# A change to a kernel

A Trainium2 kernel in raw Bass for eight cores. Each change is traced through the code before it is run; then its result is given, and at the end why.

## The inputs

From the reference program:

~~~python
kernel_name = 'mk_recurrent_d1_jaxref_1024_fedc25'
def setup_inputs(seed: int = 0):
    np.random.seed(seed)
    _w = jnp.asarray
    def _L0_attn_setup():
        import jax, jax.numpy as jnp
        import numpy as np
        DIM = 1024
        HEADS = 16
        HIDDEN = 2048
        EPS = 1e-06
        def _rmsnorm(x, scale):
            norm = jnp.linalg.norm(x, axis=-1, keepdims=True)
            return x * (scale * (x.shape[-1] ** 0.5 + EPS) / norm)
        key = jax.random.key(seed)
        ks = jax.random.split(key, 8)
        B, N, C = (4, 4096, DIM)
        s = 0.02
        return {'x': jax.random.normal(ks[0], (B, N, C), dtype=jnp.float32), 'scale1': jnp.ones((C,), jnp.float32), 'scale2': jnp.ones((C,), jnp.float32), 'gamma': jnp.ones((C,), jnp.float32), 'qkv_w': jax.random.normal(ks[1], (3 * C, C), jnp.float32) * s, 'proj_w': jax.random.normal(ks[2], (C, C), jnp.float32) * s, 'proj_b': jnp.zeros((C,), jnp.float32), 'conv1_w': jax.random.normal(ks[3], (HIDDEN, C), jnp.float32) * s, 'conv1_b': jnp.zeros((HIDDEN,), jnp.float32), 'conv2_w': jax.random.normal(ks[4], (C, HIDDEN), jnp.float32) * s, 'conv2_b': jnp.zeros((C,), jnp.float32)}
    _L0_attn_in = _L0_attn_setup()
    def _L0_ffn_setup():
        import jax, jax.numpy as jnp
        import numpy as np
        BLOCK = 16
        _GRID = jnp.array([0.0, 0.5, 1.0, 1.5, 2.0, 3.0, 4.0, 6.0], dtype=jnp.float32)
        _MID = jnp.array([0.25, 0.75, 1.25, 1.75, 2.5, 3.5, 5.0], dtype=jnp.float32)
        def fp4_quant_dequant(x):
            shape = x.shape
            xb = x.reshape(shape[:-1] + (shape[-1] // BLOCK, BLOCK))
            scale = jnp.max(jnp.abs(xb), axis=-1, keepdims=True) / 6.0
            scale = jnp.maximum(scale, jnp.float32(1e-12))
            xn = xb / scale
            idx = jnp.searchsorted(_MID, jnp.abs(xn))
            q = _GRID[idx] * jnp.sign(xn) * scale
            return q.reshape(shape)
        def fp4_linear(x, w):
            xq = fp4_quant_dequant(x)
            wq = fp4_quant_dequant(w)
            return jnp.einsum('bsk,nk->bsn', xq, wq)
        key = jax.random.key(seed)
        k1, k2, k3, k4 = jax.random.split(key, 4)
        H, I = (1024, 2816)
        x = jax.random.normal(k1, (4, 4096, H), dtype=jnp.float32)
        w_gate = jax.random.normal(k2, (I, H), dtype=jnp.float32) * 0.02
        w_up = jax.random.normal(k3, (I, H), dtype=jnp.float32) * 0.02
        w_down = jax.random.normal(k4, (H, I), dtype=jnp.float32) * 0.02
        return {'x': x, 'w_gate': w_gate, 'w_up': w_up, 'w_down': w_down}
    _L0_ffn_in = _L0_ffn_setup()
    _d = {
        "L0_attn_x": _L0_attn_in["x"],
        "L0_attn_scale1": _L0_attn_in["scale1"],
        "L0_attn_scale2": _L0_attn_in["scale2"],
        "L0_attn_gamma": _L0_attn_in["gamma"],
        "L0_attn_qkv_w": _L0_attn_in["qkv_w"],
        "L0_attn_proj_w": _L0_attn_in["proj_w"],
        "L0_attn_proj_b": _L0_attn_in["proj_b"],
        "L0_attn_conv1_w": _L0_attn_in["conv1_w"],
        "L0_attn_conv1_b": _L0_attn_in["conv1_b"],
        "L0_attn_conv2_w": _L0_attn_in["conv2_w"],
        "L0_attn_conv2_b": _L0_attn_in["conv2_b"],
        "L0_ffn_w_gate": _L0_ffn_in["w_gate"],
        "L0_ffn_w_up": _L0_ffn_in["w_up"],
        "L0_ffn_w_down": _L0_ffn_in["w_down"],
    }
    _x0 = _d["L0_attn_x"]
    _d["L0_attn_x"] = jax.random.normal(jax.random.fold_in(jax.random.key(seed), 1), (16, 2048, 1024), dtype=_x0.dtype)
    del _x0
    return _d
~~~

## The kernel

This version passes the check below. Parts that the changes do not touch are left out, as marked.

~~~python
import numpy as np
import concourse.bass as bass
import concourse.mybir as mybir
from concourse.bass_utils import run_bass_kernel_spmd
from concourse.alu_op_type import AluOpType as op
from contextlib import ExitStack
F32 = mybir.dt.float32
BF16 = mybir.dt.bfloat16
AF = mybir.ActivationFunctionType
AX = mybir.AxisListType.X
P = 128
NT = 32
NS = 8
D = 1024
HID = 2048
IFF = 2816
C32 = float(np.float32(np.float64(1024.0) ** 0.5 + 1e-6))
BASE = 16512
NXE = 22
GB = [(0, 512), (512, 512), (1024, 512), (1536, 512), (2048, 512), (2560, 256)]
TIE = float(np.float32(1.0 - 2.0 ** -22))
BIG = float(2.0 ** 22)
FLOOR = float(1.25 * 2.0 ** 22)
ENG_SEM = {"v": "V", "sc": "SC", "pe": "PE", "gp": "GP"}
class Sched:
    def __init__(self):
        self.ops = {k: [] for k in ("sy", "gp", "v", "sc", "pe")}
        self.cnt = {}
        self.ev = {}
        self.seen = {k: {} for k in self.ops}
    def add(self, eng, fn, waits=(), inc=None, ev=None):
        wl = []
        for item in waits:
            if item is None:
                continue
            sem, val = self.ev[item]
            if self.seen[eng].get(sem, 0) < val:
                self.seen[eng][sem] = val
                wl.append((sem, val))
        if ev is not None and inc is None:
            inc = ENG_SEM[eng]
        amt = 0
        if inc is not None:
            amt = 1 if inc in ("V", "SC", "PE", "GP") else 16
            self.cnt[inc] = self.cnt.get(inc, 0) + amt
        self.ops[eng].append((fn, wl, inc, amt))
        if ev is not None:
            self.ev[ev] = (inc, self.cnt[inc])
    def opt(self, name):
        return name if name in self.ev else None
def build():
    S = Sched()
    opt = S.opt
    nc = bass.Bass("TRN2", target_bir_lowering=False)
    g = {}
    for nm, shp in [("x", [NT * P, D]), ("qkvT", [8, P, 3 * D]), ("projT", [8, P, D]),
# ... lines 57 to 60 left out
        g[nm] = nc.dram_tensor(nm, shp, F32, kind="ExternalInput").ap()
    g["out"] = nc.dram_tensor("out", [NT * P, D], F32, kind="ExternalOutput").ap()
    for nm, shp in [("wqg_h", [IFF, D]), ("wqu_h", [IFF, D]), ("wqd_h", [D, IFF]),
                    ("phi_h", [NS, P, 8, 512]), ("s_h", [NT * P, D]), ("xq_h", [NT * P, D])]:
        g[nm] = nc.dram_tensor(nm, shp, BF16, kind="Internal").ap()
    with ExitStack() as es:
        ec = es.enter_context
        PS = ec(nc.psum_tensor("PS", [P, 4096], F32))
        def bank(i, n=512):
            return PS[:, 512 * i:512 * i + n]
        def at(nm, shp, dt, off):
            return nc.alloc_sbuf_tensor_at(nm, shp, dt, offset=BASE + off)
        pos = [0]
        def keep(nm, shp, dt):
            size = int(np.prod(shp[1:])) * (4 if dt == F32 else 2)
            t = at(nm, shp, dt, pos[0])
            pos[0] += (size + 31) // 32 * 32
            return t
        kvbd = [keep("kvbd%d" % i, [P, 8 * 130], BF16) for i in range(2)]
        q_am = [keep("q_am%d" % i, [P, 64], F32) for i in range(2)]
# ... lines 81 to 100 left out
        QZ = W3 + 32768
        WK = QZ + 49152
        assert WK + 74592 <= 229368 - BASE, WK + 74592
        projT = at("projT_s", [P, 8, D], BF16, W1)
        c1T = at("c1T_s", [P, 8, HID], BF16, W2)
        c2T = at("c2T_s", [P, 16, D], BF16, W3)
        qkvT = at("qkvT_s", [P, 8, 3 * D], BF16, QZ)
        stg = [at("stg%d" % i, [P, D], F32, W2 + 4096 * i) for i in range(8)]
        xf = [at("xf%d" % i, [P, D], F32, WK + 4096 * i) for i in range(3)]
        gam = [at("gam%d" % i, [P, D], BF16, WK + 12288 + 2048 * i) for i in range(2)]
        ob = [at("ob%d" % i, [P, D], BF16, WK + 16384 + 2048 * i) for i in range(2)]
        gm = at("gm", [P, D], F32, WK + 20480)
        gc2 = gm
        xa = [at("xa%d" % i, [P, D], F32, WK + 24576 + 4096 * i) for i in range(2)]
        xn1 = [at("xn1_%d" % i, [P, D], BF16, WK + 32768 + 2048 * i) for i in range(2)]
        xn1T = at("xn1T", [P, 8, 8, P], BF16, WK + 36864)
        kphi = [at("kphi%d" % i, [P, D], BF16, WK + 53248 + 2048 * i) for i in range(2)]
        vext = [at("vext%d" % i, [P, 16, 65], BF16, WK + 57344 + 2080 * i) for i in range(2)]
        sq = at("sq", [P, 512], F32, WK + 61504)
        pq = [at("pq%d" % i, [P, 512], BF16, WK + 63552 + 1024 * i) for i in range(2)]
        wst = [at("wst%d" % i, [P, D], F32, WK + 65600 + 4096 * i) for i in range(2)]
        zrow = at("zrow", [1, 390], BF16, WK + 73792)
        gb = at("gb", [P, D], F32, WK + 32768)
        phq = at("phq", [P, 8, 512], BF16, WK + 36864)
        so = [at("so%d" % i, [P, D], BF16, WK + 45056 + 2048 * i) for i in range(2)]
        xc = xa + [at("xa2", [P, D], F32, WK + 49152)]
        atz = [at("atz%d" % i, [P, D], BF16, WK + 53248 + 2048 * i) for i in range(2)]
        xn2 = [at("xn2_%d" % i, [P, D], BF16, WK + 57344 + 2048 * i) for i in range(2)]
        junk = at("junk", [P, D], BF16, WK + 61440 + 64)
        atzT = at("atzT", [P, 4, 8, P], BF16, WK + 65600)
        hdd = at("hdd", [P, 16, 512], BF16, QZ)
        xn2T = at("xn2T", [P, 4, 8, P], BF16, QZ + 16384)
        x2 = [at("x2_%d" % i, [P, D], F32, QZ + 24576 + 4096 * i) for i in range(6)]
        wg = [at("wg%d" % i, [P, 8, GB[i][1]], BF16, o) for i, o in enumerate(
            [W2, W2 + 8192, W1, W1 + 8192, QZ + 16384, QZ + 0])]
        wu = [at("wu%d" % i, [P, 8, GB[i][1]], BF16, o) for i, o in enumerate(
            [W2 + 16384, W2 + 24576, WK + 36864, WK + 65600, QZ + 8192, QZ + 4096])]
        wdA = at("wdA", [P, 16, D], BF16, W3)
        wdB = at("wdB", [P, 6, D], BF16, QZ + 24576)
        xr = [at("xr%d" % i, [P, D], F32, QZ + 36864 + 4096 * i) for i in range(3)]
        hob = ob + [at("ob2", [P, D], BF16, WK + 20480)]
        sg = [at("sg%d" % i, [P, D], F32, WK + 24576 + 4096 * i) for i in range(2)]
        sd = at("sd", [P, D], F32, WK + 32768)
        xqT = [at("xqT%d" % i, [P, 8, P], BF16, o) for i, o in enumerate(
            [WK + 22528, WK + 56320, WK + 58368])]
        hqT = [at("hqT%d" % i, [P, 22, P], BF16, WK + 45056 + 5632 * i) for i in range(2)]
        sl = [at("sl%d" % i, [P, D], BF16, WK + 60416 + 2048 * i) for i in range(2)]
        tasks = []
        def bc(ap, nb):
            return ap.rearrange("p n -> p n ()").broadcast_to([P, nb, 16])
        def blk(ap):
            return ap.rearrange("p (n b) -> p n b", b=16)
        def stage1(k, W, first, src_ev):
            nb = W // 16
# ... lines 155 to 169 left out
            S.add("v", lambda v: v.scalar_tensor_tensor(blk(y), blk(y), TIE, bc(rc, nb),
                                                        op.mult, op.mult),
                  waits=["q_rc%d" % k], ev="q_y%d" % k)
            S.add("sc", lambda s: s.activation(gm_, y, AF.Abs, scale=BIG),
                  waits=["q_y%d" % k, opt("q_out%d" % (k - 2))], ev="q_g%d" % k)
            yield W * 1.06 + 160
# ... lines 176 to 206 left out
            def __init__(self, gen):
                self.gen = gen[1] if gen else iter(())
                self.n = gen[0] if gen else 0
            def step(self):
                return next(self.gen, None)
        def xq_task(t):
            return dict(W=D, src=g["x"][P * t:P * (t + 1), :], tile=t,
                        dst=g["xq_h"][P * t:P * (t + 1), :], done="xq%d" % t)
# ... lines 215 to 227 left out
        def stored(tk):
            def post(k):
                S.add("sy", lambda s: s.dma_start(out=tk["dst"], in_=ob[k % 2][:, 0:tk["W"]]),
                      waits=["q_out%d" % k], inc="OB%d" % (k % 2), ev="q_st%d" % k)
                S.ev[tk["done"]] = S.ev["q_st%d" % k]
            return post
# ... lines 234 to 250 left out
        def stream():
            for k, tk in enumerate(tasks):
                tk["k"] = k
            load_task(tasks[0])
            prev = None
            for i, cur in enumerate(tasks + [None]):
                if i + 1 < len(tasks):
                    load_task(tasks[i + 1])
                progress[0] = i
                for c in both(cur, prev):
                    yield c
                prev = cur
        progress = [0]
        pump_it = [None]
        credit = [0.0]
        def pump(ns):
            if pump_it[0] is None:
                pump_it[0] = stream()
            credit[0] += ns
            while credit[0] > 0:
                c = next(pump_it[0], None)
                if c is None:
                    credit[0] = 0.0
                    return False
                credit[0] -= c
            return True
# ... lines 277 to 290 left out
        def load_x(t):
            S.add("sy", lambda s: s.dma_start(out=xa[t % 2][:], in_=g["x"][P * t:P * (t + 1), :]),
                  waits=[opt("xn1_%d" % (t - 2))], inc="XA%d" % (t % 2), ev="x%d" % t)
# ... lines 294 to 296 left out
        def load_q(n):
            ic, part = qk_order[n]
            S.add("sy", lambda s: s.dma_start(out=stg[n % 8][:],
                                              in_=g["qkvT"][ic, :, D * part:D * (part + 1)]),
                  waits=[opt("qc%d" % (n - 8))], inc="SG%d" % (n % 8), ev="ql%d" % n)
# ... lines 302 to 322 left out
            S.add("gp", lambda p: p.tensor_scalar(vv[b][:, 0:1], var, (32.0 / C32) ** 2, None,
                                                  op.mult),
                  waits=["mv%d" % t, opt("mrs%d" % (t - 2))], ev="vva%d" % t)
            S.add("gp", lambda p: p.tensor_scalar(vv[b][:, 1:2], var, 1e-5, None, op.add),
                  ev="vv%d" % t)
            S.add("gp", lambda p: p.tensor_tensor(vr[b][:], vv[b][:], mhalf[:], op.pow),
                  waits=["vv%d" % t, "mhalf", opt("xn1_%d" % (t - 2))], ev="vr%d" % t)
            S.add("gp", lambda p: p.tensor_scalar(m1_r[:, c:c + 1], mean, vr[b][:, 0:1], -1.0,
                                                  op.mult, op.mult),
                  waits=["vr%d" % t, opt("xn1_%d" % (t - 8))], ev="m1_%d" % t)
            S.add("gp", lambda p: p.tensor_copy(rstd_all[:, t:t + 1], vr[b][:, 1:2]),
                  ev="rstd%d" % t)
            S.add("gp", lambda p: p.tensor_scalar(mrs_all[:, t:t + 1], mean,
                                                  vr[b][:, 1:2], -1.0, op.mult, op.mult),
                  ev="mrs%d" % t)
# ... lines 338 to 363 left out
        def load_w(n):
            if n >= len(wjobs):
                return
            kind, ic, h = wjobs[n]
            src = {"p": "projT", "1": "c1T", "2": "c2T"}[kind]
            S.add("sy", lambda s: s.dma_start(out=wst[n % 2][:],
                                              in_=g[src][ic, :, D * h:D * (h + 1)]),
                  waits=[opt("wc%d" % (n - 2))], inc="WS%d" % (n % 2), ev="wl%d" % n)
        def cast_w(n):
            kind, ic, h = wjobs[n]
            if kind == "1":
                S.add("sc", lambda s: s.activation(c1T[:, ic, D * h:D * (h + 1)], wst[n % 2][:],
                                                   AF.Identity, scale=s2_fm[:, ic:ic + 1]),
                      waits=["wl%d" % n, "qc23", "qc22"], ev="wc%d" % n)
            else:
                dst = projT[:, ic, :] if kind == "p" else c2T[:, ic, :]
                S.add("gp", lambda p: p.tensor_tensor(dst, wst[n % 2][:], gm[:], op.mult),
                      waits=["wl%d" % n, "gm"], ev="wc%d" % n)
        def zero_acc(s):
            for i, w in enumerate((390, 390, 260)):
                S.add("pe", lambda pe, i=i, w=w: pe.matmul(bank(i, w), zrow[0:1, 0:P],
                                                           zrow[0:1, 0:w], start=True, stop=False),
                      waits=["zrow", opt("kvbd%d_5" % (s - 1))])
        def acc(p_):
            return PS[:, 512 * (p_ // 3) + 130 * (p_ % 3):512 * (p_ // 3) + 130 * (p_ % 3) + 130]
        def kv_mm(t):
            b = t % 2
            for p_ in range(8):
                S.add("pe", lambda pe, p_=p_: pe.matmul(
                    acc(p_), kphi[b][:, P * p_:P * (p_ + 1)],
                    vext[b][:].rearrange("p h e -> p (h e)")[:, 130 * p_:130 * (p_ + 1)],
                    start=False, stop=(t % 16 == 15 and p_ in (2, 5, 7))),
                    waits=["kve%d_0" % t, "kve%d_1" % t, "kve%d_2" % t, "kve%d_3" % t,
                           "vones%d" % b],
                    ev="kvm%d" % t if p_ == 7 else None)
# ... lines 399 to 411 left out
        def kv_group(t, gi):
# ... lines 413 to 421 left out
            if gi < 2:
                S.add("sc", lambda s: s.activation(sq[:], bk, AF.Square),
                      waits=["kv%d_%d" % (t, gi), opt("sqfree")], ev="kvr%d" % n)
                S.add("sc", lambda s: s.activation(kphi[b][:, 512 * gi:512 * (gi + 1)], sq[:],
                                                   AF.Exp, scale=-0.5),
                      waits=["kvr%d" % n, opt("kvm%d" % (t - 2))], ev="kve%d_%d" % (t, gi))
                S.ev["sqfree"] = S.ev["kve%d_%d" % (t, gi)]
            else:
                h0 = 8 * (gi - 2)
                S.add("sc", lambda s: s.copy(vext[b][:, h0:h0 + 8, 0:64],
                                             bk.rearrange("p (h e) -> p h e", e=64)),
                      waits=["kv%d_%d" % (t, gi), opt("kvm%d" % (t - 2))],
                      ev="kve%d_%d" % (t, gi))
                S.ev["kvr%d" % n] = S.ev["kve%d_%d" % (t, gi)]
        def q_group(s, qc):
# ... lines 437 to 439 left out
            for ic in range(8):
                S.add("pe", lambda pe, ic=ic: pe.matmul(
                    bk, qkvT[:, ic, P * qc:P * (qc + 1)], xn1T[:, h:h + 4, ic, :],
                    start=(ic == 0), stop=(ic == 7)),
                    waits=["xn1T%d" % (4 * s + 3), "qc%d" % (16 + ic), opt("qr%d" % (n - 2))],
                    ev="q%d_%d" % (s, qc) if ic == 7 else None)
            S.add("sc", lambda sc: sc.activation(sq[:], bk, AF.Square),
                  waits=["q%d_%d" % (s, qc), "sqfree"], ev="qr%d" % n)
            S.add("sc", lambda sc: sc.activation(pq[n % 2][:], sq[:], AF.Exp, scale=-0.5),
                  waits=["qr%d" % n, opt("ps%d" % (n - 2))], ev="qe%d" % n)
            S.ev["sqfree"] = S.ev["qe%d" % n]
            S.add("sc", lambda sc: sc.dma_start(out=g["phi_h"][s, :, qc, :], in_=pq[n % 2][:]),
                  waits=["qe%d" % n], inc="PH%d" % (n % 2), ev="ps%d" % n)
        load_w(0)
        load_w(1)
        nw = 0
        for t in range(NT):
            for gi in range(4):
                kv_group(t, gi)
                if gi == 0 and t + 2 < NT:
                    front(t + 2)
                    if t + 4 < NT:
                        load_x(t + 4)
                pump(1900)
            if t % 16 == 0:
                if t == 16:
# ... lines 466 to 468 left out
            elif t >= 1:
                kv_mm(t - 1)
            pump(800)
            while nw < len(wjobs) and nw < (t + 1) * 1.3:
                cast_w(nw)
                load_w(nw + 2)
                nw += 1
            if t % 4 == 3 and t < NT - 1:
                for qc in range(8):
                    q_group(t // 4, qc)
                    pump(1900)
        XB = [3, 4, 5, 2]
        YB = [(0, 1), (6, 7)]
        ycount = [0]
        def load_phq(s):
            S.add("sy", lambda y: y.dma_start(out=phq[:], in_=g["phi_h"][s]),
                  waits=["ps%d" % (8 * s + 7), "ps%d" % (8 * s + 6), "q6_7",
                         opt("at%d" % (4 * s - 1))],
                  inc="PQ", ev="phq%d" % s)
        def load_xc(t):
            w = [opt("x2r%d" % (t - 3))]
            if t < 3:
                w += ["xn1_31", "xn1_30", "xn1T31", "q7_7" if t == 2 else None]
            S.add("sy", lambda y: y.dma_start(out=xc[t % 3][:], in_=g["x"][P * t:P * (t + 1), :]),
                  waits=w, inc="XC%d" % (t % 3), ev="xc%d" % t)
        def prep_xc(t):
            S.add("sc", lambda s: s.activation(xc[t % 3][:], xc[t % 3][:], AF.Identity,
                                               scale=rstd_all[:, t:t + 1],
                                               bias=mrs_all[:, t:t + 1]),
                  waits=["xc%d" % t, "mrs%d" % t], ev="xcn%d" % t)
            S.add("gp", lambda p: p.tensor_tensor(xc[t % 3][:], xc[t % 3][:], gb[:], op.add),
                  waits=["xcn%d" % t, "gb"], ev="xcg%d" % t)
        def attn(t):
            s, j, b, q = t // 4, t % 4, t % 2, t // 16
            for p_ in range(8):
                o = 512 * XB[p_ // 3] + 130 * (p_ % 3)
                w = ["phq%d" % s, "kvbd%d_5" % q, "kvr127"]
                if p_ == 0:
                    w += [opt("atz%d" % (t - 1)), opt("gel%d_14" % (s - 1)),
                          opt("gel%d_15" % (s - 1))]
                S.add("pe", lambda pe, p_=p_, o=o: pe.matmul(
                    PS[:, o:o + 130], phq[:, p_, P * j:P * (j + 1)],
                    kvbd[q][:, 130 * p_:130 * (p_ + 1)], start=True, stop=True),
                    waits=w, ev="at%d" % t if p_ == 7 else None)
        def attn_z(t):
            j, b, s = t % 4, t % 2, t // 4
            views = []
            for i, n in enumerate((6, 6, 4)):
                v3 = PS[:, 512 * XB[i]:512 * XB[i] + 65 * n].rearrange("p (h c) -> p h c", c=65)
                views.append((6 * i, n, v3))
            for h0, n, v3 in views:
                S.add("v", lambda v, h0=h0, n=n, v3=v3: v.tensor_scalar(
                    den[b][:, h0:h0 + n].rearrange("p h -> p h ()"), v3[:, :, 64:65], 1e-6, None,
                    op.add), waits=["at%d" % t, opt("zz%d" % (t - 2))], ev="den%d_%d" % (t, h0))
            S.add("v", lambda v: v.reciprocal(zz[b][:], den[b][:]),
                  waits=["den%d_12" % t, opt("atz%d" % (t - 2))], ev="zz%d" % t)
            for h0, n, v3 in views:
                S.add("v", lambda v, h0=h0, n=n, v3=v3: v.tensor_tensor(
                    atz[b][:, 64 * h0:64 * (h0 + n)].rearrange("p (h e) -> p h e", e=64),
                    v3[:, :, 0:64],
                    zz[b][:, h0:h0 + n].rearrange("p h -> p h ()").broadcast_to([P, n, 64]),
                    op.mult),
                    waits=["zz%d" % t, opt("atT%d" % (t - 2))],
                    ev="atz%d" % t if h0 == 12 else None)
            S.add("sy", lambda y: y.dma_start_transpose(out=atzT[:, j, :, :], in_=atz[b][:]),
                  waits=["atz%d" % t, opt("pj%d" % (t - 4)), "wc38", "wc39"],
                  inc="AT%d" % b, ev="atT%d" % t)
        def take_y():
            n = ycount[0]
            ycount[0] += 1
            return n, YB[n % 2]
        def proj(t):
            n, (b0, b1) = take_y()
            for hh, bk in enumerate((b0, b1)):
                for ic in range(8):
                    w = ["atT%d" % t, "wc7", opt("yf%d" % (n - 2))]
                    if n < 2:
                        w += ["kvbd1_5", "qr63", "qr62"]
                    S.add("pe", lambda pe, ic=ic, hh=hh, bk=bk: pe.matmul(
                        bank(bk), atzT[:, t % 4, ic, :], projT[:, ic, 512 * hh:512 * (hh + 1)],
                        start=(ic == 0), stop=(ic == 7)),
                        waits=w, ev="pj%d" % t if (ic == 7 and hh == 1) else None)
            x2b = x2[t % 6]
            for hh, bk in enumerate((b0, b1)):
                c = slice(512 * hh, 512 * (hh + 1))
                S.add("v", lambda v, bk=bk, c=c: v.tensor_tensor(x2b[:, c], bank(bk),
                                                                 xc[t % 3][:, c], op.add),
                      waits=["pj%d" % t, "xcg%d" % t, "q7_7", opt("sst%d" % (t - 6)),
                             opt("s%d" % (t - 6))],
                      ev="x2_%d" % t if hh == 1 else None)
            S.ev["yf%d" % n] = S.ev["x2_%d" % t]
            S.ev["x2r%d" % t] = S.ev["x2_%d" % t]
            c8 = t % 8
            b = t % 2
            S.add("sc", lambda s: s.activation(junk[:], x2b[:], AF.Square,
                                               accum_out=ssq_r[:, c8:c8 + 1]),
                  waits=["x2_%d" % t, opt("rs2_%d" % (t - 8))], ev="ssq%d" % t)
            S.add("gp", lambda p: p.tensor_scalar(ssq_r[:, c8:c8 + 1], ssq_r[:, c8:c8 + 1],
                                                  C32 ** -2, None, op.mult),
                  waits=["ssq%d" % t], ev="ssm%d" % t)
            S.add("gp", lambda p: p.tensor_tensor(rs2_r[:, c8:c8 + 1], ssq_r[:, c8:c8 + 1],
                                                  mhalf[:, 0:1], op.pow),
                  waits=["ssm%d" % t, "mhalf", opt("xn2_%d" % (t - 8))], ev="rs2_%d" % t)
            S.add("sc", lambda s: s.activation(xn2[b][:], x2b[:], AF.Identity,
                                               scale=rs2_r[:, c8:c8 + 1]),
                  waits=["rs2_%d" % t, opt("xn2T%d" % (t - 2))], ev="xn2_%d" % t)
            S.add("sy", lambda y: y.dma_start_transpose(out=xn2T[:, t % 4, :, :], in_=xn2[b][:]),
                  waits=["xn2_%d" % t, opt("c1_%d_15" % (t // 4 - 1))],
                  inc="X2%d" % b, ev="xn2T%d" % t)
            S.add("gp", lambda p: p.tensor_tensor(x2b[:], x2b[:], gc2[:], op.add),
                  waits=["xn2_%d" % t, "gc2"], ev="x2c%d" % t)
        def conv1(s, oc):
            bk = bank(XB[oc % 4])
            for ic in range(8):
                w = []
                if ic == 0:
                    w = ["xn2T%d" % (4 * s + i) for i in range(4)] + ["wc23", "wc22"]
                    w += [opt("gel%d_%d" % (s, oc - 4)), opt("gel%d_%d" % (s - 1, oc + 12)),
                          "atz%d" % (4 * s + 3), opt("c2_%d" % (4 * s - 1)), "kvbd1_5"]
                S.add("pe", lambda pe, ic=ic: pe.matmul(
                    bk, c1T[:, ic, P * oc:P * (oc + 1)], xn2T[:, :, ic, :],
                    start=(ic == 0), stop=(ic == 7)),
                    waits=w, ev="c1_%d_%d" % (s, oc) if ic == 7 else None)
            S.add("sc", lambda sc: sc.activation(hdd[:, oc, :], bk, AF.Gelu,
                                                 bias=c1b_fm[:, oc:oc + 1]),
                  waits=["c1_%d_%d" % (s, oc), opt("c2_%d" % (4 * s - 1)), "q7_7"],
                  ev="gel%d_%d" % (s, oc))
        cur_y = {}
        def conv2(t, hh):
            if hh == 0:
                cur_y[t] = take_y()
            n, bks = cur_y[t]
            s = t // 4
            for ic in range(16):
                S.add("pe", lambda pe, ic=ic: pe.matmul(
                    bank(bks[hh]), hdd[:, ic, P * (t % 4):P * (t % 4 + 1)],
                    c2T[:, ic, 512 * hh:512 * (hh + 1)], start=(ic == 0), stop=(ic == 15)),
                    waits=["gel%d_%d" % (s, ic), opt("yf%d" % (n - 2)), "wc39"],
                    ev=("c2_%d" % t if hh else "c2h_%d" % t) if ic == 15 else None)
        def s_out(t):
            n, bks = cur_y[t]
            for hh in range(2):
                c = slice(512 * hh, 512 * (hh + 1))
                S.add("v", lambda v, hh=hh, c=c: v.tensor_tensor(
                    so[t % 2][:, c], bank(bks[hh]), x2[t % 6][:, c], op.add),
                    waits=["c2_%d" % t, "x2c%d" % t, opt("sst%d" % (t - 2)), "q7_7"],
                    ev="s%d" % t if hh == 1 else None)
            S.ev["yf%d" % n] = S.ev["s%d" % t]
            S.add("sy", lambda y: y.dma_start(out=g["s_h"][P * t:P * (t + 1), :],
                                              in_=so[t % 2][:]),
                  waits=["s%d" % t], inc="SO%d" % (t % 2), ev="sst%d" % t)
        kv_mm(31)
        evac(1)
        load_phq(0)
        S.add("sy", lambda y: y.dma_start(out=gb[:], in_=g["projb"].rearrange("d -> () d")
                                          .broadcast_to([P, D])),
              waits=["xn1T31", "xn1T30"], inc="GB", ev="gb_l")
        for j in range(4):
            attn(j)
            attn_z(j)
            q_group(7, 2 * j)
            q_group(7, 2 * j + 1)
            pump(1000)
        S.add("gp", lambda p: p.tensor_tensor(gb[:], gb[:], gm[:], op.mult),
              waits=["gb_l", "wc39"], ev="gb")
        for t in range(3):
            load_xc(t)
        c2b_t = at("c2b_t", [P, D], F32, QZ)
        S.add("sy", lambda y: y.dma_start(out=c2b_t[:], in_=g["c2b"].rearrange("d -> () d")
                                          .broadcast_to([P, D])),
              waits=["q7_7"], inc="GC", ev="c2b_l")
        S.add("gp", lambda p: p.tensor_tensor(gc2[:], c2b_t[:], gm[:], op.mult),
              waits=["c2b_l", "gb"], ev="gc2")
        for t in range(3):
            prep_xc(t)
        for j in range(4):
            proj(j)
            if j == 0:
                load_xc(3)
                prep_xc(3)
            pump(2000)
        load_phq(1)
        FW = []
        def load_wblock(dst, src, r0, nr, waits, ev):
            FW.append(ev)
            S.add("sy", lambda y: y.dma_start_transpose(out=dst, in_=g[src][r0:r0 + nr, :]),
                  waits=waits, inc="F_" + ev, ev=ev)
        def wrows(nm, r0, nr):
            return ["w%s%d" % (nm, r) for r in range(r0 // P, (r0 + nr + P - 1) // P)]
        def gate_block(i, waits):
            r0, nr = GB[i]
            load_wblock(wg[i][:], "wqg_h", r0, nr, wrows("g", r0, nr) + waits, "fg%d" % i)
        def up_block(i, waits):
            r0, nr = GB[i]
            load_wblock(wu[i][:], "wqu_h", r0, nr, wrows("u", r0, nr) + waits, "fu%d" % i)
        for s in range(NS):
            for oc in range(16):
                conv1(s, oc)
                if s + 1 < NS and oc in (3, 6, 9):
                    tt = 4 * (s + 1) + (oc - 3) // 3
                    load_xc(tt)
                    prep_xc(tt)
                pump(1700)
            if s + 1 == NS:
                for i in (0, 1):
                    gate_block(i, ["c1_7_15"])
                for i in (0, 1):
                    up_block(i, ["c1_7_15"])
                gate_block(4, ["c1_7_15"])
            for j in range(4):
                t2 = 4 * (s + 1) + j
                if s + 1 < NS:
                    attn(t2)
                    attn_z(t2)
                conv2(4 * s + j // 2, j % 2)
                if j == 3 or j == 1:
                    s_out(4 * s + j // 2)
                    pump(500)
                else:
                    pump(1500)
            if s + 1 < NS:
                if s + 2 < NS:
                    load_phq(s + 2)
                else:
                    up_block(2, ["at31"])
                for j in range(4):
                    proj(4 * (s + 1) + j)
                    if j == 0:
                        load_xc(4 * (s + 1) + 3)
                        prep_xc(4 * (s + 1) + 3)
                    pump(1900)
                if s + 2 == NS:
                    gate_block(2, ["pj31"])
                    gate_block(3, ["pj31"])
                    up_block(3, ["pj31"])
            for j in (2, 3):
                for hh in range(2):
                    conv2(4 * s + j, hh)
                    pump(2400)
                s_out(4 * s + j)
        up_block(4, ["c2_31"])
        gate_block(5, ["c2_31"])
        up_block(5, ["c2_31"])
        wd_ev = ["wd%d_%d" % (r, ci) for r in range(8) for ci in range(3)]
        done_pump = [False]
        def need_task(name):
            while name not in S.ev:
                if not pump(500):
                    raise RuntimeError(name)
        def load_xqT(t):
            need_task("xq%d" % t)
            S.add("sy", lambda y: y.dma_start_transpose(out=xqT[t % 3][:],
                                                        in_=g["xq_h"][P * t:P * (t + 1), :]),
                  waits=["xq%d" % t, opt("gu%d" % (t - 3)), "xn2T31", "atT31", "gc2", "x2c31"],
                  inc="XQ%d" % (t % 3), ev="xqT%d" % t)
# ... lines 724 to 727 left out
        for c0 in (0, 8):
            S.add("sy", lambda y, c0=c0: y.dma_start_transpose(
                out=wdA[:, c0:c0 + 8, :], in_=g["wqd_h"][:, P * c0:P * (c0 + 8)]),
                waits=wd_ev + ["c2_31"], inc="F_wd%d" % c0, ev="fd%d" % c0)
        S.add("sy", lambda y: y.dma_start_transpose(
            out=wdB[:], in_=g["wqd_h"][:, P * 16:P * 22]),
            waits=["s31", "s30"], inc="F_wd16", ev="fd16")
        PAIRS = [0, 1, 2, 3]
        pcount = [0]
        def take_pair():
            n = pcount[0]
            pcount[0] += 1
            return n, 2 * (n % 4)
        CH = [(0, 1024, (0, 1)), (1024, 1024, (2, 3)), (2048, 768, (4, 5))]
        first_f = ["yf%d" % (ycount[0] - 1), "yf%d" % (ycount[0] - 2), "gel7_15", "atz31"]
        def gu(t, ci):
            c0, cw, blocks = CH[ci]
            uses = []
            for kind, wts, evp in (("g", wg, "fg"), ("u", wu, "fu")):
                n, b0 = take_pair()
                last = (kind == "u" and ci == 2)
                for ic in range(8):
                    for j, bi in enumerate(blocks):
                        S.add("pe", lambda pe, wts=wts, bi=bi, j=j, b0=b0, ic=ic: pe.matmul(
                            bank(b0 + j, GB[bi][1]), xqT[t % 3][:, ic, :], wts[bi][:, ic, :],
                            start=(ic == 0), stop=(ic == 7)),
                            waits=["xqT%d" % t, evp + "%d" % bi, opt("pf%d" % (n - 4))] + first_f,
                            ev="%s%d_%d" % (kind, t, ci) if (ic == 7 and j == 1) else None)
                uses.append((n, b0))
            if True:
                S.ev["gu%d" % t] = S.ev["u%d_%d" % (t, ci)]
            (n, b0), (nu, bu) = uses
            m = 3 * t + ci
            S.add("sc", lambda s: s.activation(sg[m % 2][:, 0:cw], PS[:, 512 * b0:512 * b0 + cw],
                                               AF.Silu),
                  waits=["g%d_%d" % (t, ci), opt("h%d" % (m - 2)), "x2_31"], ev="sg%d" % m)
            S.ev["pf%d" % n] = S.ev["sg%d" % m]
            return m, cw, nu, bu
        def h_first(k, m, cw, nu, bu, t, ci):
            def first():
                S.add("v", lambda v: v.tensor_tensor(xf[k % 3][:, 0:cw],
                                                     PS[:, 512 * bu:512 * bu + cw],
                                                     sg[m % 2][:, 0:cw], op.mult),
                      waits=["sg%d" % m, "u%d_%d" % (t, ci), opt("q_nq%d" % (k - 3))],
                      ev="h%d" % m)
                S.ev["pf%d" % nu] = S.ev["h%d" % m]
            return first
        def h_post(i, cw, t, ci):
            def post(k):
                kc = CH[ci][0] // P
                S.add("sy", lambda y: y.dma_start_transpose(
                    out=hqT[t % 2][:, kc:kc + cw // P, :], in_=hob[i % 3][:, 0:cw]),
                    waits=["q_out%d" % k, opt("dn%d" % (t - 2)), "sst31", "sst30", "s31"],
                    inc="HT%d_%d" % (t % 2, ci), ev="hqT%d_%d" % (t, ci))
                S.ev["hfree%d" % i] = S.ev["hqT%d_%d" % (t, ci)]
            return post
        def down(t):
            n, b0 = take_pair()
            for kc in range(22):
                for hh in range(2):
                    wt = wdA[:, kc, 512 * hh:512 * (hh + 1)] if kc < 16 else \
                        wdB[:, kc - 16, 512 * hh:512 * (hh + 1)]
                    S.add("pe", lambda pe, kc=kc, hh=hh, wt=wt, b0=b0: pe.matmul(
                        bank(b0 + hh), hqT[t % 2][:, kc, :], wt,
                        start=(kc == 0), stop=(kc == 21)),
                        waits=["hqT%d_%d" % (t, min(kc // 8, 2)), opt("pf%d" % (n - 4)),
                               "fd%d" % min(kc // 8 * 8, 16)],
                        ev="dn%d" % t if (kc == 21 and hh == 1) else None)
# ... lines 796 to 799 left out
        def load_fin(t):
            S.add("sy", lambda y: y.dma_start(out=sl[t % 2][:], in_=g["s_h"][P * t:P * (t + 1), :]),
                  waits=["sst%d" % t, opt("o1_%d" % (t - 2)), "xn2T31", "xn2T30", "ssq31"],
                  inc="SL%d" % (t % 2), ev="sl%d" % t)
            S.add("sy", lambda y: y.dma_start(out=xr[t % 3][:], in_=g["x"][P * t:P * (t + 1), :]),
                  waits=[opt("ost%d" % (t - 3)), "s31", "s30"], inc="XR%d" % (t % 3),
                  ev="xr%d" % t)
        def final(t):
            S.add("v", lambda v: v.tensor_tensor(sd[:], sd[:], sl[t % 2][:], op.mult),
                  waits=["sd%d" % t, "sl%d" % t], ev="o1_%d" % t)
            S.add("v", lambda v: v.tensor_tensor(xr[t % 3][:], xr[t % 3][:], sd[:], op.add),
                  waits=["o1_%d" % t, "xr%d" % t], ev="o2_%d" % t)
            S.add("sy", lambda y: y.dma_start(out=g["out"][P * t:P * (t + 1), :],
                                              in_=xr[t % 3][:]),
                  waits=["o2_%d" % t], inc="OS%d" % (t % 3), ev="ost%d" % t)
        def o_free(i):
            return ["hfree%d" % (i - 3)] + (["q_st%d" % (k0 - 1), "q_st%d" % (k0 - 2), "gc2",
                                             "x2c31"] if i < 3 else [])
        def x_post(i, t):
            def post(k):
                S.add("sy", lambda s: s.dma_start(out=g["xq_h"][P * t:P * (t + 1), :],
                                                  in_=hob[i % 3][:]),
                      waits=["q_out%d" % k], inc="HX%d" % (i % 3), ev="xq%d" % t)
                S.ev["hfree%d" % i] = S.ev["xq%d" % t]
            return post
# ... lines 825 to 840 left out
        def run(i, cur):
            if i + 1 in ftasks:
                load_task(ftasks[i + 1])
            for _ in both(cur, prev[0]):
                pass
            prev[0] = cur
        def load_ahead(t):
            if t < NT and "xq%d" % t in S.ev and "xqT%d" % t not in S.ev:
                load_xqT(t)
# ... lines 850 to 874 left out
        sems = {nm: ec(nc.semaphore(nm)) for nm in sorted(S.cnt)}
        with nc.Block() as block:
            def emit(key):
                def body(eng):
                    for fn, waits, inc, amt in S.ops[key]:
                        for smn, val in waits:
                            eng.wait_ge(sems[smn], val)
                        ins = fn(eng)
                        if inc is not None and ins is not None:
                            ins.then_inc(sems[inc], amt)
                    if key == "sy":
                        for smn, val in sorted(S.cnt.items()):
                            eng.wait_ge(sems[smn], val)
                return body
# ... lines 889 to 894 left out
def fm(v, n):
    return np.ascontiguousarray(v.reshape(n, P).T)
def kernel(**inputs):
    a = {k: np.asarray(v, dtype=np.float32) for k, v in inputs.items()}
    x = np.ascontiguousarray(a["L0_attn_x"])
    B, N, C = x.shape
# ... lines 901 to 922 left out
~~~

## The check

Each version is built for the chip and then run in the instruction-level simulator with its race detector on. The run must end, and the outputs must be finite and agree with the reference within bounds. A version can fail by a data race, a semaphore race, a deadlock, NaN or inf, wrong values, a read of memory that it has not written, or a refusal by the build. The simulator fills memory that was never written with NaN and refuses most reads of bytes that still belong to an earlier tile.

## Change 1, to the kernel above

~~~diff
--- before.py
+++ after.py
@@ -123,14 +123,15 @@
         gb = at("gb", [P, D], F32, WK + 32768)
         phq = at("phq", [P, 8, 512], BF16, WK + 36864)
         so = [at("so%d" % i, [P, D], BF16, WK + 45056 + 2048 * i) for i in range(2)]
-        xc = xa + [at("xa2", [P, D], F32, WK + 49152)]
         atz = [at("atz%d" % i, [P, D], BF16, WK + 53248 + 2048 * i) for i in range(2)]
-        xn2 = [at("xn2_%d" % i, [P, D], BF16, WK + 57344 + 2048 * i) for i in range(2)]
+        xn2 = [at("xn2_%d" % i, [P, D], BF16, o) for i, o in enumerate(
+            [WK + 57344, WK + 59392, QZ + 45056, QZ + 47104])]
         junk = at("junk", [P, D], BF16, WK + 61440 + 64)
         atzT = at("atzT", [P, 4, 8, P], BF16, WK + 65600)
         hdd = at("hdd", [P, 16, 512], BF16, QZ)
         xn2T = at("xn2T", [P, 4, 8, P], BF16, QZ + 16384)
-        x2 = [at("x2_%d" % i, [P, D], F32, QZ + 24576 + 4096 * i) for i in range(6)]
+        xx = xa + [at("xx%d" % (i + 2), [P, D], F32, o) for i, o in enumerate(
+            [WK + 49152] + [QZ + 24576 + 4096 * j for j in range(5)])]
         wg = [at("wg%d" % i, [P, 8, GB[i][1]], BF16, o) for i, o in enumerate(
             [W2, W2 + 8192, W1, W1 + 8192, QZ + 16384, QZ + 0])]
         wu = [at("wu%d" % i, [P, 8, GB[i][1]], BF16, o) for i, o in enumerate(
@@ -486,26 +487,30 @@
                          opt("at%d" % (4 * s - 1))],
                   inc="PQ", ev="phq%d" % s)
         def load_xc(t):
-            w = [opt("x2r%d" % (t - 3))]
-            if t < 3:
-                w += ["xn1_31", "xn1_30", "xn1T31", "q7_7" if t == 2 else None]
-            S.add("sy", lambda y: y.dma_start(out=xc[t % 3][:], in_=g["x"][P * t:P * (t + 1), :]),
-                  waits=w, inc="XC%d" % (t % 3), ev="xc%d" % t)
+            w = [opt("s%d" % (t - 8))]
+            if t < 8:
+                w += ["xn1_31", "xn1_30", "xn1T31", "q7_7" if t >= 2 else None]
+            S.add("sy", lambda y: y.dma_start(out=xx[t % 8][:], in_=g["x"][P * t:P * (t + 1), :]),
+                  waits=w, inc="XC%d" % (t % 8), ev="xc%d" % t)
         def prep_xc(t):
-            S.add("sc", lambda s: s.activation(xc[t % 3][:], xc[t % 3][:], AF.Identity,
+            xb = xx[t % 8]
+            S.add("sc", lambda s: s.activation(xb[:], xb[:], AF.Identity,
                                                scale=rstd_all[:, t:t + 1],
                                                bias=mrs_all[:, t:t + 1]),
                   waits=["xc%d" % t, "mrs%d" % t], ev="xcn%d" % t)
-            S.add("gp", lambda p: p.tensor_tensor(xc[t % 3][:], xc[t % 3][:], gb[:], op.add),
+            S.add("gp", lambda p: p.tensor_tensor(xb[:], xb[:], gb[:], op.add),
                   waits=["xcn%d" % t, "gb"], ev="xcg%d" % t)
+        AB = [0, 1, 6]
+        AB0 = [3, 4, 5]
+        yfree = [None, None]
         def attn(t):
             s, j, b, q = t // 4, t % 4, t % 2, t // 16
+            ab = AB if s else AB0
             for p_ in range(8):
-                o = 512 * XB[p_ // 3] + 130 * (p_ % 3)
+                o = 512 * ab[p_ // 3] + 130 * (p_ % 3)
                 w = ["phq%d" % s, "kvbd%d_5" % q, "kvr127"]
                 if p_ == 0:
-                    w += [opt("atz%d" % (t - 1)), opt("gel%d_14" % (s - 1)),
-                          opt("gel%d_15" % (s - 1))]
+                    w += [opt("atz%d" % (t - 1))] + (yfree if s else [])
                 S.add("pe", lambda pe, p_=p_, o=o: pe.matmul(
                     PS[:, o:o + 130], phq[:, p_, P * j:P * (j + 1)],
                     kvbd[q][:, 130 * p_:130 * (p_ + 1)], start=True, stop=True),
@@ -514,7 +519,8 @@
             j, b, s = t % 4, t % 2, t // 4
             views = []
             for i, n in enumerate((6, 6, 4)):
-                v3 = PS[:, 512 * XB[i]:512 * XB[i] + 65 * n].rearrange("p (h c) -> p h c", c=65)
+                o = 512 * (AB if s else AB0)[i]
+                v3 = PS[:, o:o + 65 * n].rearrange("p (h c) -> p h c", c=65)
                 views.append((6 * i, n, v3))
             for h0, n, v3 in views:
                 S.add("v", lambda v, h0=h0, n=n, v3=v3: v.tensor_scalar(
@@ -530,34 +536,34 @@
                     op.mult),
                     waits=["zz%d" % t, opt("atT%d" % (t - 2))],
                     ev="atz%d" % t if h0 == 12 else None)
+            if s:
+                yfree[:] = ["atz%d" % t] * 2
             S.add("sy", lambda y: y.dma_start_transpose(out=atzT[:, j, :, :], in_=atz[b][:]),
                   waits=["atz%d" % t, opt("pj%d" % (t - 4)), "wc38", "wc39"],
                   inc="AT%d" % b, ev="atT%d" % t)
         def take_y():
             n = ycount[0]
             ycount[0] += 1
-            return n, YB[n % 2]
+            return n % 2, YB[n % 2]
         def proj(t):
             n, (b0, b1) = take_y()
             for hh, bk in enumerate((b0, b1)):
                 for ic in range(8):
-                    w = ["atT%d" % t, "wc7", opt("yf%d" % (n - 2))]
-                    if n < 2:
+                    w = ["atT%d" % t, "wc7", yfree[n]]
+                    if t < 2:
                         w += ["kvbd1_5", "qr63", "qr62"]
                     S.add("pe", lambda pe, ic=ic, hh=hh, bk=bk: pe.matmul(
                         bank(bk), atzT[:, t % 4, ic, :], projT[:, ic, 512 * hh:512 * (hh + 1)],
                         start=(ic == 0), stop=(ic == 7)),
                         waits=w, ev="pj%d" % t if (ic == 7 and hh == 1) else None)
-            x2b = x2[t % 6]
+            x2b = xx[t % 8]
             for hh, bk in enumerate((b0, b1)):
                 c = slice(512 * hh, 512 * (hh + 1))
                 S.add("v", lambda v, bk=bk, c=c: v.tensor_tensor(x2b[:, c], bank(bk),
-                                                                 xc[t % 3][:, c], op.add),
-                      waits=["pj%d" % t, "xcg%d" % t, "q7_7", opt("sst%d" % (t - 6)),
-                             opt("s%d" % (t - 6))],
+                                                                 x2b[:, c], op.add),
+                      waits=["pj%d" % t, "xcg%d" % t],
                       ev="x2_%d" % t if hh == 1 else None)
-            S.ev["yf%d" % n] = S.ev["x2_%d" % t]
-            S.ev["x2r%d" % t] = S.ev["x2_%d" % t]
+            yfree[n] = "x2_%d" % t
             c8 = t % 8
             b = t % 2
             S.add("sc", lambda s: s.activation(junk[:], x2b[:], AF.Square,
@@ -569,14 +575,16 @@
             S.add("gp", lambda p: p.tensor_tensor(rs2_r[:, c8:c8 + 1], ssq_r[:, c8:c8 + 1],
                                                   mhalf[:, 0:1], op.pow),
                   waits=["ssm%d" % t, "mhalf", opt("xn2_%d" % (t - 8))], ev="rs2_%d" % t)
-            S.add("sc", lambda s: s.activation(xn2[b][:], x2b[:], AF.Identity,
+            S.add("sc", lambda s: s.activation(xn2[t % 4][:], x2b[:], AF.Identity,
                                                scale=rs2_r[:, c8:c8 + 1]),
-                  waits=["rs2_%d" % t, opt("xn2T%d" % (t - 2))], ev="xn2_%d" % t)
-            S.add("sy", lambda y: y.dma_start_transpose(out=xn2T[:, t % 4, :, :], in_=xn2[b][:]),
-                  waits=["xn2_%d" % t, opt("c1_%d_15" % (t // 4 - 1))],
-                  inc="X2%d" % b, ev="xn2T%d" % t)
+                  waits=["rs2_%d" % t, opt("xn2T%d" % (t - 4)), "q7_7"], ev="xn2_%d" % t)
             S.add("gp", lambda p: p.tensor_tensor(x2b[:], x2b[:], gc2[:], op.add),
                   waits=["xn2_%d" % t, "gc2"], ev="x2c%d" % t)
+        def turn_xn2(t):
+            S.add("sy", lambda y: y.dma_start_transpose(out=xn2T[:, t % 4, :, :],
+                                                        in_=xn2[t % 4][:]),
+                  waits=["xn2_%d" % t, opt("c1_%d_15" % (t // 4 - 1))],
+                  inc="X2%d" % (t % 4), ev="xn2T%d" % t)
         def conv1(s, oc):
             bk = bank(XB[oc % 4])
             for ic in range(8):
@@ -584,7 +592,7 @@
                 if ic == 0:
                     w = ["xn2T%d" % (4 * s + i) for i in range(4)] + ["wc23", "wc22"]
                     w += [opt("gel%d_%d" % (s, oc - 4)), opt("gel%d_%d" % (s - 1, oc + 12)),
-                          "atz%d" % (4 * s + 3), opt("c2_%d" % (4 * s - 1)), "kvbd1_5"]
+                          "atz3", "kvbd1_5"]
                 S.add("pe", lambda pe, ic=ic: pe.matmul(
                     bk, c1T[:, ic, P * oc:P * (oc + 1)], xn2T[:, :, ic, :],
                     start=(ic == 0), stop=(ic == 7)),
@@ -603,17 +611,17 @@
                 S.add("pe", lambda pe, ic=ic: pe.matmul(
                     bank(bks[hh]), hdd[:, ic, P * (t % 4):P * (t % 4 + 1)],
                     c2T[:, ic, 512 * hh:512 * (hh + 1)], start=(ic == 0), stop=(ic == 15)),
-                    waits=["gel%d_%d" % (s, ic), opt("yf%d" % (n - 2)), "wc39"],
+                    waits=["gel%d_%d" % (s, ic), yfree[n], "wc39"],
                     ev=("c2_%d" % t if hh else "c2h_%d" % t) if ic == 15 else None)
         def s_out(t):
             n, bks = cur_y[t]
             for hh in range(2):
                 c = slice(512 * hh, 512 * (hh + 1))
                 S.add("v", lambda v, hh=hh, c=c: v.tensor_tensor(
-                    so[t % 2][:, c], bank(bks[hh]), x2[t % 6][:, c], op.add),
+                    so[t % 2][:, c], bank(bks[hh]), xx[t % 8][:, c], op.add),
                     waits=["c2_%d" % t, "x2c%d" % t, opt("sst%d" % (t - 2)), "q7_7"],
                     ev="s%d" % t if hh == 1 else None)
-            S.ev["yf%d" % n] = S.ev["s%d" % t]
+            yfree[n] = "s%d" % t
             S.add("sy", lambda y: y.dma_start(out=g["s_h"][P * t:P * (t + 1), :],
                                               in_=so[t % 2][:]),
                   waits=["s%d" % t], inc="SO%d" % (t % 2), ev="sst%d" % t)
@@ -631,7 +639,7 @@
             pump(1000)
         S.add("gp", lambda p: p.tensor_tensor(gb[:], gb[:], gm[:], op.mult),
               waits=["gb_l", "wc39"], ev="gb")
-        for t in range(3):
+        for t in range(8):
             load_xc(t)
         c2b_t = at("c2b_t", [P, D], F32, QZ)
         S.add("sy", lambda y: y.dma_start(out=c2b_t[:], in_=g["c2b"].rearrange("d -> () d")
@@ -639,13 +647,11 @@
               waits=["q7_7"], inc="GC", ev="c2b_l")
         S.add("gp", lambda p: p.tensor_tensor(gc2[:], c2b_t[:], gm[:], op.mult),
               waits=["c2b_l", "gb"], ev="gc2")
-        for t in range(3):
+        for t in range(4):
             prep_xc(t)
         for j in range(4):
             proj(j)
-            if j == 0:
-                load_xc(3)
-                prep_xc(3)
+            turn_xn2(j)
             pump(2000)
         load_phq(1)
         FW = []
@@ -662,13 +668,28 @@
             r0, nr = GB[i]
             load_wblock(wu[i][:], "wqu_h", r0, nr, wrows("u", r0, nr) + waits, "fu%d" % i)
         for s in range(NS):
+            nxt = s + 1 < NS
             for oc in range(16):
                 conv1(s, oc)
-                if s + 1 < NS and oc in (3, 6, 9):
-                    tt = 4 * (s + 1) + (oc - 3) // 3
-                    load_xc(tt)
-                    prep_xc(tt)
-                pump(1700)
+                if nxt and oc in (2, 4, 6, 8):
+                    prep_xc(4 * (s + 1) + (oc - 2) // 2)
+                pump(800)
+                if nxt and oc in (1, 3, 5, 7):
+                    attn(4 * (s + 1) + oc // 2)
+                    attn_z(4 * (s + 1) + oc // 2)
+                    if oc == 7 and s + 2 < NS:
+                        load_phq(s + 2)
+                    if oc == 7 and s + 2 == NS:
+                        up_block(2, ["at31"])
+                if nxt and oc in (9, 11, 13, 15):
+                    proj(4 * (s + 1) + (oc - 9) // 2)
+                pump(600 if nxt else 900)
+            for j in range(4 if nxt else 0):
+                turn_xn2(4 * (s + 1) + j)
+            if s + 2 == NS:
+                gate_block(2, ["pj31"])
+                gate_block(3, ["pj31"])
+                up_block(3, ["pj31"])
             if s + 1 == NS:
                 for i in (0, 1):
                     gate_block(i, ["c1_7_15"])
@@ -676,36 +697,12 @@
                     up_block(i, ["c1_7_15"])
                 gate_block(4, ["c1_7_15"])
             for j in range(4):
-                t2 = 4 * (s + 1) + j
-                if s + 1 < NS:
-                    attn(t2)
-                    attn_z(t2)
-                conv2(4 * s + j // 2, j % 2)
-                if j == 3 or j == 1:
-                    s_out(4 * s + j // 2)
-                    pump(500)
-                else:
-                    pump(1500)
-            if s + 1 < NS:
-                if s + 2 < NS:
-                    load_phq(s + 2)
-                else:
-                    up_block(2, ["at31"])
-                for j in range(4):
-                    proj(4 * (s + 1) + j)
-                    if j == 0:
-                        load_xc(4 * (s + 1) + 3)
-                        prep_xc(4 * (s + 1) + 3)
-                    pump(1900)
-                if s + 2 == NS:
-                    gate_block(2, ["pj31"])
-                    gate_block(3, ["pj31"])
-                    up_block(3, ["pj31"])
-            for j in (2, 3):
                 for hh in range(2):
                     conv2(4 * s + j, hh)
-                    pump(2400)
+                    pump(2700)
                 s_out(4 * s + j)
+                if s + 2 < NS:
+                    load_xc(4 * (s + 2) + j)
         up_block(4, ["c2_31"])
         gate_block(5, ["c2_31"])
         up_block(5, ["c2_31"])
@@ -739,7 +736,7 @@
             pcount[0] += 1
             return n, 2 * (n % 4)
         CH = [(0, 1024, (0, 1)), (1024, 1024, (2, 3)), (2048, 768, (4, 5))]
-        first_f = ["yf%d" % (ycount[0] - 1), "yf%d" % (ycount[0] - 2), "gel7_15", "atz31"]
+        first_f = ["s31", "s30", "gel7_15", "atz31"]
         def gu(t, ci):
             c0, cw, blocks = CH[ci]
             uses = []
~~~

### Trace

1. The hunks, in order.
- Layout: `xc` (3 buffers) and `x2` (6) merge into `xx` (8). `xn2` grows from 2 to 4 buffers, the new ones at QZ+45056 and QZ+47104.
- `load_xc`/`prep_xc`: index t%8, semaphores XC0..XC7, wait `s(t-8)`.
- `attn`/`attn_z`: banks 0,1,6 for s>=1 and 3,4,5 for s=0; a `yfree` pair is introduced.
- `take_y`/`proj`: n becomes 0/1, and the residual add runs in place.
- `xn2`: index t%4; its transpose moves to `turn_xn2` with semaphores X20..X23.
- `conv1`: waits `atz(4s+3)` and `c2_(4s-1)` become `atz3`.
- `conv2`/`s_out`: `yfree`, `xx`.
- Main: eight loads and four preps up front. attn and proj are interleaved into the conv1 loop; loads follow `s_out`.
- `first_f`: names `s31`, `s30`.

2. Layout in bytes. `xa` gives xx[0], xx[1] at WK+24576 and WK+28672. The list of 1+5 offsets gives xx[2] at WK+49152..53248 and xx[3..7] at QZ+24576..45056. The new `xn2` buffers take QZ+45056..49152, and WK = QZ+49152. `hdd` ends at QZ+16384 and `xn2T` at QZ+24576. `so` ends at WK+49152 and `atz` starts at WK+53248. Nothing live together overlaps.

3. Is the old content of these bytes dead at the first write? QZ held `qkvT` (49152 bytes), whose last reader is `q7_7`. `load_xc` waits `"q7_7" if t >= 2`, which covers xx[2] (upper half of `xn1T`) and xx[3..7]. xx[0], xx[1] wait `xn1_31`, `xn1_30`. The ScalarE write of `xn2[t % 4]` also lists `"q7_7"`. The event exists, because the eight loads follow the loop that calls `q_group(7, 7)`. `c2b_t` is QZ..QZ+4096, outside xx.

4. xx reuse. For s=0 tiles 4..7 are already loaded; preps come at oc 2,4,6,8. In iteration s, `load_xc(4 * (s + 2) + j)` follows `s_out(4s+j)` and waits `s(4s+j)`, exactly t-8. Middle trip s=3: tile 20 goes into slot 4 after s12. Last, s=5: tiles 28..31, slots 4..7, after s20..s23. Before s(t-8), the slot was read by ssq and xn2 (ScalarE) and rewritten by x2c (GpSimd). x2c waits xn2, and `s_out` waits `"x2c%d" % t`, so a wait on s covers every reader. XC(t%8) has one DMA in flight: the previous one was consumed by xcn before s(t-8).

5. The in-place add `x2b = bank + x2b` waits `pj` and `xcg`. It writes exactly the elements it reads, one input in PSUM and one in SBUF, which VectorE may do. The dropped `q7_7`, `sst(t-6)`, `s(t-6)` guarded the separate x2 buffer; the slot is now guarded at its load. At oc 9,11,13,15 the preps at oc 2,4,6,8 are all already issued, so the `xcg` names exist.

6. PSUM pairs: can attn hit banks 0,1,6 while VectorE still reads them? Before s=0, proj(0..3) take n = 0,1,0,1, leaving yfree = [x2_2, x2_3]. attn(4) at oc 1 waits both. attn_z(4) sets both to atz4. attn(5..7) wait atz(t-1). proj(4) and proj(5) wait atz7, and proj(6), proj(7) wait x2_4, x2_5. conv2(0) then takes n=0 and waits x2_6, and `s_out(0)` stores s0. conv2(1) waits x2_7; conv2(2) waits s0; conv2(3) waits s1. At s=1 attn(8) waits s2 and s3. Each iteration calls `take_y` eight times, so parity stays aligned. `n` does not change between the two halves of a conv2. No gap remains.

7. `if t < 2` in proj: n is now always 0 or 1, while the wait belonged to the first two uses. Those uses are t=0 and t=1, so the waits on `kvbd1_5`, `qr63`, `qr62` remain. attn(4) reaches bank 6 after those through x2_2 and x2_3.

8. conv1 banks 3,4,5,2. attn(0..3) used 3,4,5, finished by atz3; bank 2 was cleared by `kvbd1_5`. After that, until the final phase, only conv1 uses them, guarded by gel(oc-4) or gel of s-1, oc+12. The removed `c2_` wait was PE on PE; `hdd` is still protected because gel waits `c2_(4s-1)` on ScalarE. The attn waits on gel are gone, but attn no longer uses those banks once gel events exist.

9. xn2T: one buffer of four slots. turn_xn2(4(s+1)+j) is called after the oc loop, so `opt("c1_%d_15" % (t // 4 - 1))` resolves to c1_s_15 and is a real wait. Had it stayed inside proj, the name would have been missing. xn2[t%4] waits xn2T(t-4), issued in the prior iteration; that also separates the uses of X2(t%4). conv1(s+1) waits all four transposes.

10. atzT slot j waits pj(t-4), and atz[b] waits atT(t-2), both issued earlier. `load_phq(s+2)` at oc 7 waits at(4s+7), which attn has just issued. The single PQ semaphore has been met by attn of block s+1 before that.

11. Could the `sy` queue deadlock, as turn_xn2 waits c1_s_15 there? Waits resolve from `S.ev` at the time of the call, so every wait refers to an operation already added, and each queue runs in the order of adding. The order of adding is a valid order for all engines, hence no cycle.

12. Final-phase reuse of bytes. wdB covers xx[3..5] and waits s31, s30, later on VectorE than s27..s29. xr covers xx[6], xx[7] and xn2[2], xn2[3]; s31 follows c2_31, which follows conv1 of s=7 and all of xn2T28..31. sg covers xx[0], xx[1] with tiles 24 and 25, and names only `x2_31`, which now precedes s24 and s25 on VectorE. Is that a race? sg also waits `g`, from a matmul that waited `first_f` with s31, so s25 is ordered before it. hqT over xx[2] waits s31.

13. xqT[1] and xqT[2] cover xn2[0], xn2[1], now last read by xn2T28 and xn2T29 on X20 and X21, while the load names only `xn2T31` on X23. Earlier on the same queue, `up_block(4, ["c2_31"])` made `sy` wait for a matmul that depends on all four transposes. The same wait covers `sl`.

14. Missing names. `up_block(2)` now comes at s=6, oc 7, and needs wu8..wu11 from the pump. Pumped before the loop: 32·8400 + 56·1900 + 4000 + 8000 = 387200. Each new iteration adds 22400+21600 = 44000 against 48400 before. At this point: 387200+264000+10600 = 661800, against 708800. The task costs and order are partly left out (stage1, stage2, both). One printed yield is `W * 1.06 + 160` = 1245. Even if all forty-four gate and up tasks had to be done by then, they would have to cost about 15000 each to be late, roughly twelve such passes. The risk is small but cannot be closed from the printed lines. `at31` and `pj31` exist: 28+3 at oc 7, and 28+(15-9)//2 at oc 15.

15. Semaphores grow by 7 (XC 3 to 8, X2 2 to 4), and the printed names come to roughly a hundred at most. The Trainium skill's overview gives 256 per core. `yf` and `x2r` have no remaining printed user.

16. Weighing: no failing access was found. The riskiest new access is attn writing banks 0,1,6 between proj and conv2, closed by `[opt("atz%d" % (t - 1))] + (yfree if s else [])` together with `yfree[:] = ["atz%d" % t] * 2`. The open remainder is the reduced pump budget before `up_block(2)`. The forecast is a pass.

Verdict before the run: it passes the check (chance of passing: 87 in 100).

### Result

The version passed the check. It also gave the right result on a Trainium2 chip.

## Why change 1 passed

A near version failed with a data race:

~~~text
RaceCondition: Single-core race (core 0)
WRITE(xn2T_117) without proper synchronization with prior op READ(xn2T_117) which is PE instruction #2063, but this WRITE is only synchronized with PE instructions through #2022. The current op is SDMA packets on HWDGE queue of SP (qSPDynamicHW) engines 0,1,2,3,4,5,6,7,8,9,10,11,12,13,14,15 (#272 on engine 0).
Prior Instruction I-10783 :  PE Matmult out=[dt.float32@PS_set+2048:[[4096, 128], [1, 512]]] in=[dt.bfloat16@xn2T_117_set:[[4096, 128], [1024, 4], [1, 128]], dt.bfloat16@c1T_s_72_set+1664:[[16384, 128], [1, 128]]] start_tensor_calc=True stop_tensor_calc=False tile_size=(128, 128) tile_position=(0, 0) 
[cut]
~~~

From that version to this one (the hunks that bear on the fault; 2 others are left out):

~~~diff
--- before.py
+++ after.py
@@ -575,12 +576,14 @@
                                                   mhalf[:, 0:1], op.pow),
                   waits=["ssm%d" % t, "mhalf", opt("xn2_%d" % (t - 8))], ev="rs2_%d" % t)
-            S.add("sc", lambda s: s.activation(xn2[b][:], x2b[:], AF.Identity,
+            S.add("sc", lambda s: s.activation(xn2[t % 4][:], x2b[:], AF.Identity,
                                                scale=rs2_r[:, c8:c8 + 1]),
-                  waits=["rs2_%d" % t, opt("xn2T%d" % (t - 2))], ev="xn2_%d" % t)
-            S.add("sy", lambda y: y.dma_start_transpose(out=xn2T[:, t % 4, :, :], in_=xn2[b][:]),
-                  waits=["xn2_%d" % t, opt("c1_%d_15" % (t // 4 - 1))],
-                  inc="X2%d" % b, ev="xn2T%d" % t)
+                  waits=["rs2_%d" % t, opt("xn2T%d" % (t - 4)), "q7_7"], ev="xn2_%d" % t)
             S.add("gp", lambda p: p.tensor_tensor(x2b[:], x2b[:], gc2[:], op.add),
                   waits=["xn2_%d" % t, "gc2"], ev="x2c%d" % t)
+        def turn_xn2(t):
+            S.add("sy", lambda y: y.dma_start_transpose(out=xn2T[:, t % 4, :, :],
+                                                        in_=xn2[t % 4][:]),
+                  waits=["xn2_%d" % t, opt("c1_%d_15" % (t // 4 - 1))],
+                  inc="X2%d" % (t % 4), ev="xn2T%d" % t)
         def conv1(s, oc):
             bk = bank(XB[oc % 4])
@@ -681,4 +685,6 @@
                     proj(4 * (s + 1) + (oc - 9) // 2)
                 pump(600 if nxt else 900)
+            for j in range(4 if nxt else 0):
+                turn_xn2(4 * (s + 1) + j)
             if s + 2 == NS:
                 gate_block(2, ["pj31"])
~~~

The riskiest place is the single `xn2T` buffer. Block s+1's `proj` calls now sit inside block s's `conv1` loop, while its matmuls still read `xn2T`. The guard is `opt("c1_%d_15" % (t // 4 - 1))`, and `opt` returns `None` for a name not yet in `S.ev`. This version calls `turn_xn2(4 * (s + 1) + j)` after the oc loop, so `c1_s_15` exists and the wait is real. The code decides the rule: a wait counts only if its event was added earlier.

The near version issued the transpose inside `proj`. At oc 9, 11 and 13 the name is absent and the wait vanishes; at oc 15 it exists, since `conv1(s, 15)` comes first. The message names a write of `xn2T` on SP's queue against a PE read, #2063, ordered only through #2022. The read uses `c1T` offset 1664 = 128·13 and PS column 2048 = bank 4 = `XB[1]`, so it is `conv1` at oc 13, ic 0. The writing tile is not named; likely one of the first three. With `turn_xn2` deferred, a block's four `xn2` tiles wait together, hence `xn2[t % 4]` and the wait on `xn2T(t-4)`.

The trace in hindsight. Step 9 decided it. Its "Had it stayed inside proj, the name would have been missing" is false for one of four calls: at oc 15 the name exists; it is missing at oc 9, 11 and 13. Step 6, "Each iteration calls `take_y` eight times": s=7 calls it four times; parity holds. Step 3, "upper half of `xn1T`": xx[2] covers 4096 of 16384 bytes, the last quarter. Step 8 rests partly on the left-out bank choices of `kv_group`, `q_group` and `evac`, without saying so. Step 14 names its left-out lines; its sums recount to 661800 and 708800. The pass settles its doubt: `wu8` to `wu11` existed by then.

To carry over. When a block of calls moves earlier in a kernel whose waits are looked up by name as the program is built, check for each call in turn that every optional event is already recorded there; a missing one silently removes the wait.
